# A change to a kernel

A Trainium2 kernel in raw Bass. Each change is traced through the code before it is run; then its result is given, and at the end why.

## The inputs

From the reference program:

~~~python
kernel_name = 'mk_flamingo_gated_d1_seqx_r8_08fc00'
~~~

The reference program's inputs, by name, type and shape:

~~~text
x: float32 [64, 128, 128]
ctx_768: float32 [64, 77, 96]
g_xattn: float32 [1]
g_ffn: float32 [1]
L0_xattn_Wq: float32 [128, 128]
L0_xattn_bq: float32 [128]
L0_xattn_Wk: float32 [96, 128]
L0_xattn_bk: float32 [128]
L0_xattn_Wv: float32 [96, 128]
L0_xattn_bv: float32 [128]
L0_xattn_Wo: float32 [128, 128]
L0_xattn_bo: float32 [128]
L0_ffn_router_w: float32 [32, 128]
L0_ffn_router_bias: float32 [32]
L0_ffn_gate_w: float32 [32, 128, 128]
L0_ffn_up_w: float32 [32, 128, 128]
L0_ffn_down_w: float32 [32, 128, 128]
L0_ffn_sgate_w: float32 [512, 128]
L0_ffn_sup_w: float32 [512, 128]
L0_ffn_sdown_w: float32 [128, 512]
~~~

## The kernel

This version passes the check below. Parts that the changes do not touch are left out, as marked.

~~~python
from contextlib import ExitStack
import concourse.bass as bass
from concourse import mybir
F32 = mybir.dt.float32
BF16 = mybir.dt.bfloat16
U32 = mybir.dt.uint32
I32 = mybir.dt.int32
ALU = mybir.AluOpType
ACT = mybir.ActivationFunctionType
AX_X = mybir.AxisListType.X
B, T, D = 64, 128, 128
NKV, CKV = 77, 96
NH = 16
HD = D // NH
CLAMP = 10000.0
EPS = 1e-5
E, H = 32, 128
TOPK = 4
HS = 512
NS = HS // 128
TOKENS = B * T
CHUNKS = B // 4
EARLY = 1
MID = 10
ROW = D + 2
STRIDE = TOKENS + 128
DUMMY = E * STRIDE
XROWS = DUMMY + 128
TILES = 288
U3 = 18
X_PARTS = (2, 14, 16, 32)
TG = TILES // U3
EAT = 20
TW = EAT + U3 + 2
EW = 2 * H + D
PER = 2
DEEP = 3
FIRST, LAST, FULL = -2, 8, 12
UNIT_AT = (1, 5, 9, 13)
PADS_SP = 16
NOWHERE = 1 << 20
C_ID, C_TRI, C_ONE, C_IOTA, C_EOFF, C_T, C_DEST, C_STEP, C_PADD, C_P, C_MASK, C_IND, C_TIND, C_END = (
    0, 128, 256, 384, 416, 448, 466, 474, 478, 479, 480, 484, 492, 500)
W_Q, W_O, W_R, W_SG, W_SU, W_SD, W_END = 0, 128, 256, 288, 800, 1312, 1824
V_RB, V_BO, V_BQ, V_GX, V_GF, V_END = 0, 32, 160, 161, 162, 163
GH = 4
NG = NH // GH
GK = GH * NKV
CH = GK // 128
TAIL = GK - 128 * CH
FILLS = NG * CH // 4 + 1
GC = GH * HD + GH
GS = 4 * GC
def build(nc, x, ctxT, wkv, wts, vecs, consts, experts, out):
    x_rows = nc.dram_tensor("x_rows", (XROWS, ROW), F32).ap()
    y_rows = nc.dram_tensor("y_rows", (TOKENS * TOPK, D), F32).ap()
    tab_dram = nc.dram_tensor("tab_dram", (TG, TW), I32).ap()
    with ExitStack() as stack:
        def sb(name, shape, dt=F32):
            return stack.enter_context(nc.sbuf_tensor(name, shape, dt))
        def sem(name):
            return stack.enter_context(nc.semaphore(name))
        def sems(name, n=2):
            return [sem(f"{name}{i}") for i in range(n)]
        cst = sb("cst", [128, C_END])
# ... lines 66 to 103 left out
        mv2 = sb("mv2", [128, 2])
        lv2 = sb("lv2", [128, 1])
        rs2 = sb("rs2", [128, 1])
        payload = sb("payload", [128, 2, TOPK, ROW])
        lg = sb("lg", [128, E])
        top = sb("top", [128, 8])
        ntop = sb("ntop", [128, 1])
        idx = sb("idx", [128, 8], U32)
        onehot = sb("onehot", [128, TOPK, E], BF16)
        e4 = sb("e4", [128, TOPK])
        se4 = sb("se4", [128, 1])
        rse4 = sb("rse4", [128, 1])
        pos = sb("pos", [128, E])
        prod = sb("prod", [128, TOPK, E])
        slotf = sb("slotf", [128, TOPK])
        slot = sb("slot", [128, 2, TOPK], U32)
        two_steps = sb("two_steps", [128, TOPK], I32)
        cnt = sb("cnt", [128, E])
        cnti = sb("cnti", [128, E], I32)
        ntilei = sb("ntilei", [128, E], I32)
# ... lines 124 to 146 left out
        ps = stack.enter_context(nc.psum_tensor("ps", [128, 8, 512], F32))
# ... lines 148 to 152 left out
        s_x = sems("s_x", 4)
        s_zero, s_tg, s_eps, s_bq, s_b2g = (sem(n) for n in ("s_zero", "s_tg", "s_eps", "s_bq", "s_b2g"))
        s_tri, s_base0, s_dest0, s_pad = sem("s_tri"), sem("s_base0"), sem("s_dest0"), sem("s_pad")
        ctx_in, sent = sems("ctx_in"), sems("sent")
        names = (
            "st1_d mv1_d lv1_d rs1_d xc_d xn_d xnT_p xnT_d kv_p kv_d q_p q_d vt_p vt_d s_p mx_d mxc_d diff0_d "
            "diff1_d relu0_d relu1_d tails_d pt_p pt_d pv_p rden_d on_d oT_p oT_d y_p xb_d x1_d st2_d mv2_d "
            "lv2_d rs2_d x2_d copies_d x2T_p x2T_d x2Ta_d lg_p lg_d top_d ntop_d idx_d oh_d pre_p pos_d base_d "
            "prod_d slotf_d slot_d e4_d rse_d gate_d pidx_d ")
        S = {n: sem(n) for n in names.split()}
# ... lines 163 to 174 left out
        def need(eng, s, count):
            if not isinstance(count, int) or count > 0:
                eng.wait_ge(s, count)
        passed = sem("passed")
        half_d = sem("half_d")
        def need_first(eng, s, count):
            need(eng, s, count)
            if not isinstance(count, int):
                eng.sem_inc(passed, 1)
        def pipeline(eng, step):
            for i in range(FIRST, FULL):
                step(i, i % 2, lambda k, i=i: 0 <= i + k < B)
            with eng.Fori(FULL // 4, B // 4 - 1) as j:
                for u in range(4):
                    step(4 * j + u, u % 2, lambda k: True)
            for i in range(B - 4, B + LAST):
                step(i, i % 2, lambda k, i=i: 0 <= i + k < B)
        def upto(m, u, each, slots=2):
            return each * ((m - u) // slots) if isinstance(m, int) else each // slots * (m - u)
        def counts(eng, j, last=0, dma=False):
# ... lines 195 to 218 left out
        X_WAITS = {FIRST: (0,), 0: (1,), FULL - 1: (2, 3)}
        block = stack.enter_context(nc.Block())
        @block.sync
        def _(sp):
# ... lines 223 to 227 left out
            def load_ctx(m, u):
                sp.dma_start(ctx_sb[:, u, :], ctxT[:, bass.ds(m * NKV, NKV)]).then_inc(ctx_in[u], 16)
# ... lines 230 to 240 left out
            later = {0: lambda: load_x(2),
                     1: lambda: load_x(3),
                     B - 4: lambda: sp.dma_start(w[:, W_SG:], wts[:, W_SG:]).then_inc(s_moe, 16)}
            def step(i, u, has):
                if has(2) and not (isinstance(i, int) and i < 0):
                    need(sp, kv_p, i + 1)
                    load_ctx(i + 2, u)
                if isinstance(i, int) and i in later:
                    later[i]()
            pipeline(sp, step)
# ... lines 251 to 271 left out
                load_weights(es[u], u)
            sp.wait_ge(t_padded, 16 * (PADS_SP + 1))
            sp.wait_ge(t_padded2, 16 * (E - PADS_SP))
            for u in range(2):
                sp.wait_ge(sent[u], 64 * (B // 2))
            firsts = numbers(sp, tab_sb, 0, U3, XROWS - 128)
            for u in range(U3 // 2):
                load_rows(firsts[u], u)
# ... lines 280 to 306 left out
        @block.gpsimd
        def _(pool):
            pool.wait_ge(s_cst, 16)
            for v in range(2):
                nc.gpsimd.tensor_copy(payload[:, v, :, D:D + 1].rearrange("p k o -> p (k o)").bitcast(I32),
                                          cst[:, C_DEST + v * TOPK:C_DEST + (v + 1) * TOPK])
            nc.gpsimd.tensor_copy(two_steps[:, :], cst[:, C_STEP:C_STEP + TOPK]).then_inc(s_dest0, 1)
            nc.gpsimd.memset(pad[:, :], 0.0).then_inc(s_pad, 1)
            pool.wait_ge(s_pad, 1)
            nc.gpsimd.tensor_copy(pad[:, D:D + 1].bitcast(U32), cst[:, C_PADD:C_PADD + 1]).then_inc(s_pad, 2)
            pool.wait_ge(s_b2g, 1)
            pool.wait_ge(s_dest0, 1)
            def next_index(m, v):
                need(pool, sent[v], upto(m, v, 64))
                need_first(pool, pidx_d, m - 1)
                field = payload[:, v, :, D:D + 1].rearrange("p k o -> p (k o)").bitcast(I32)
                nc.gpsimd.tensor_tensor(field, field, two_steps[:, :], ALU.add).then_inc(pidx_d, 1)
            def centered(m, v):
                need(pool, rs1_d, m + 1)
                need(pool, xnT_p, m - 1)
                need_first(pool, xn_d, m)
                nc.gpsimd.tensor_tensor(xc[:, :], x_all[:, bass.ds(m * D, D)],
                                        mv1[:, v, 0:1].broadcast_to([128, D]), ALU.subtract).then_inc(xc_d, 1)
            def normed(m, v):
                need(pool, xc_d, m + 1)
                nc.gpsimd.tensor_tensor(xn[:, v, :], xc[:, :], rs1[:, v:v + 1].broadcast_to([128, D]),
                                        ALU.mult).then_inc(xn_d, 1)
            def biased(m):
                need(pool, xn_d, m + 1)
                xm = x_all[:, bass.ds(m * D, D)]
                nc.gpsimd.tensor_tensor(xm, xm, bias2[:, :], ALU.add).then_inc(xb_d, 1)
            def product(m):
                need(pool, pos_d, m + 1)
                nc.gpsimd.tensor_tensor(prod[:, :, :], onehot[:, :, :],
                                        pos[:, :].unsqueeze(1).broadcast_to([128, TOPK, E]),
                                        ALU.mult).then_inc(prod_d, 1)
            def scatter_rows(m, v):
                need(pool, pidx_d, m + 1)
                need(pool, copies_d, m + 1)
                need_first(pool, slot_d, m + 1)
                for k in range(TOPK):
                    nc.gpsimd.indirect_dma_start(
                        x_rows, bass.IndirectOffsetOnAxis(ap=slot[:, v, k:k + 1], axis=0),
                        payload[:, v, k, :], None).then_inc(sent[v], 16)
            def step(i, u, has):
                o = 1 - u
                if isinstance(i, int) and i in X_WAITS:
                    for q in X_WAITS[i]:
                        pool.wait_ge(s_x[q], 16)
                if has(-7):
                    product(i - 7)
                    next_index(i - 7, o)
                if has(2):
                    centered(i + 2, u)
                    normed(i + 2, u)
                if has(-2):
                    biased(i - 2)
                if has(-7):
                    scatter_rows(i - 7, o)
            pipeline(pool, step)
            pool.wait_ge(t_tab, 2)
            pool.dma_start(tab_dram, tab[0:TG, :]).then_inc(t_store, 16)
            pool.wait_ge(t_store, 16)
            pool.dma_start(tab_sb[:, :], tab_dram.rearrange("(o n) k -> o (n k)", o=1)).then_inc(t_load, 16)
            def scatter(n, u):
                need_first(pool, y_d[u % PER], n[u // PER + 3])
                nc.gpsimd.indirect_dma_start(
                    y_rows, bass.IndirectOffsetOnAxis(ap=xin[:, u, D:D + 1].bitcast(U32), axis=0), y_sb[:, u, :], None,
                    bounds_check=TOKENS * TOPK - 1, oob_is_err=False).then_inc(y_sent[u], 16)
            with pool.Fori(0, TG) as j:
                n = counts(pool, j, U3 // PER)
# ... lines 378 to 380 left out
        def _(act):
# ... lines 382 to 388 left out
            def deviation1(m, v):
                need(act, mv1_d, m + 1)
                need(act, xn_d, m - 1)
                nc.scalar.activation(lv1[:, v:v + 1], mv1[:, v, 1:2], ACT.Ln, bias=eps[:, :]).then_inc(lv1_d, 1)
            def scale1(m, v):
                need(act, lv1_d, m + 1)
                nc.scalar.activation(rs1[:, v:v + 1], lv1[:, v:v + 1], ACT.Exp, scale=-0.5).then_inc(rs1_d, 1)
            def evacuate_xnT(m, v):
                need(act, xnT_p, m + 1)
                need(act, q_p, m - 1)
                nc.scalar.copy(xnT[:, v, :], ps_f[:, 0:T]).then_inc(xnT_d, 1)
            def evacuate_q(m, v):
                need(act, q_p, m + 1)
                need(act, s_p, 2 * (m - 1))
                nc.scalar.activation(qT[:, v, :], ps_f[:, 0:T], ACT.Identity, bias=bq_s[:, :],
                                     scale=HD ** -0.5).then_inc(q_d, 1)
            def evacuate_v(m, v):
                need(act, vt_p, m + 1)
                need(act, pv_p, FILLS * (m - 1))
                nc.scalar.copy(vt[:, v, :, :, 0:GH * HD],
                               ps_f[:, 0:CH * D].rearrange("p (c g d) -> p c g d", c=CH, g=NG))
                for n in range(2):
                    rows = slice(64 * n, 64 * n + TAIL)
                    r = nc.scalar.copy(vtail[rows, v, :, n, 0:GH * HD],
                                       ps_f[rows, CH * D:(CH + 1) * D].rearrange(
                                           "p (g m d) -> p g m d", m=2, d=GH * HD)[:, :, n, :])
                r.then_inc(vt_d, 1)
            def relu(m, v, n):
                p = prob[:, v, 2 * n:2 * n + 2, 0:128 * CH]
                need(act, (diff0_d, diff1_d)[n], m + 1)
                nc.scalar.activation(p, p, ACT.Relu, scale=-1.0).then_inc((relu0_d, relu1_d)[n], 1)
            def relu_tails(m, v):
                need(act, diff0_d, m + 1)
                need(act, diff1_d, m + 1)
                need(act, pt_p, FILLS * (m - 1))
                nc.scalar.activation(ptail[:, v, :, 0:TAIL], prob[:, v, :, 128 * CH:GK], ACT.Relu,
                                     scale=-1.0).then_inc(tails_d, 1)
            def fill(m, f):
                n = 4 if f < FILLS - 1 else NG // 2
                need(act, pt_p, FILLS * m + f + 1)
                need(act, pv_p, FILLS * (m - 1) + f + 1)
                nc.scalar.activation(pT[:, f, 0:n, :].rearrange("p a b -> p (a b)"), ps_p[:, 0:n * T], ACT.Exp,
                                     scale=-1.0).then_inc(pt_d, 1)
            def evacuate_oT(m):
                need(act, oT_p, m + 1)
                need(act, y_p, m)
                nc.scalar.copy(oT[:, :], ps_b[:, 0:T]).then_inc(oT_d, 1)
            def deviation2(m):
                need(act, mv2_d, m + 1)
                need(act, x2_d, m)
                nc.scalar.activation(lv2[:, :], mv2[:, 1:2], ACT.Ln, bias=eps[:, :]).then_inc(lv2_d, 1)
                need(act, lv2_d, m + 1)
                nc.scalar.activation(rs2[:, :], lv2[:, :], ACT.Exp, scale=-0.5).then_inc(rs2_d, 1)
            def evacuate_x2T(m):
                need(act, x2T_p, m + 1)
                need(act, lg_p, m)
                nc.scalar.copy(x2T[:, :], ps_b[:, 0:T]).then_inc(x2T_d, 1)
                nc.scalar.copy(x2T_all[:, bass.ds(m * T, T)], ps_b[:, 0:T]).then_inc(x2Ta_d, 1)
            def copies(m, v):
                need(act, x2_d, m + 1)
                nc.scalar.copy(payload[:, v, 1:TOPK, 0:D],
                               payload[:, v, 0:1, 0:D].broadcast_to([128, TOPK - 1, D])).then_inc(copies_d, 1)
            def exponents(m):
                need(act, ntop_d, m + 1)
                need(act, gate_d, m)
                nc.scalar.activation(e4[:, :], top[:, 0:TOPK], ACT.Exp, bias=ntop[:, :],
                                     accum_out=se4[:, :]).then_inc(e4_d, 1)
            def step(i, u, has):
                o = 1 - u
                if has(-7):
                    evacuate_x2T(i - 7)
                    copies(i - 7, o)
                if has(-3):
                    relu(i - 3, o, 0)
                if has(0):
                    evacuate_xnT(i, u)
                if has(-4):
                    fill(i - 4, 2)
                if has(2):
                    deviation1(i + 2, u)
                if has(-7):
                    exponents(i - 7)
                if has(0):
                    evacuate_q(i, u)
                if has(2):
                    scale1(i + 2, u)
                if has(-2):
                    relu(i - 2, u, 1)
                if has(-3):
                    fill(i - 3, 0)
                if has(-6):
                    deviation2(i - 6)
                if has(-5):
                    evacuate_oT(i - 5)
                if has(-2):
                    evacuate_v(i - 2, u)
                if has(-3):
                    fill(i - 3, 1)
                    relu_tails(i - 3, o)
            pipeline(act, step)
            nc.scalar.preload_act_table(ACT.Silu)
            def ssilu(n, u):
# ... lines 491 to 525 left out
        def _(dve):
# ... lines 527 to 548 left out
            def statistics1(m, v):
                nc.vector.bn_stats(st1[:, v, :], x_all[:, bass.ds(m * D, D)]).then_inc(st1_d, 1)
            def moments1(m, v):
                need(dve, xn_d, m - 1)
                need_first(dve, st1_d, m + 1)
                nc.vector.bn_aggr(mv1[:, v, :], st1[:, v, :]).then_inc(mv1_d, 1)
            def masked(m, v):
                need(dve, kv_p, m + 1)
                need(dve, vt_p, m - 1)
                nc.vector.tensor_tensor(
                    kvbd[:, v, :, :, :],
                    ps_f[:, 0:2 * NKV].rearrange("p (n k) -> p n k", n=2).unsqueeze(2).broadcast_to(
                        [128, 2, GH, NKV]), mask, ALU.mult).then_inc(kv_d, 1)
            def maxima(m, n):
                need(dve, s_p, 2 * m + n + 1)
                nc.vector.reduce_max(mx[:, 2 * GH * n:2 * GH * (n + 1)].rearrange("p (g a) -> p g a", a=GH),
                                     ps[:, 2 * n:2 * n + 2, 0:GK].rearrange("p g (a k) -> p g a k", k=NKV),
                                     AX_X).then_inc(mx_d, 1)
            def clamped(m):
                need(dve, mx_d, 2 * m + 2)
                nc.vector.tensor_scalar(mxc[:, :], mx[:, :], -CLAMP, CLAMP, ALU.max, ALU.min).then_inc(mxc_d, 1)
            def difference(m, v, n):
                need(dve, mxc_d, m + 1)
                need(dve, pt_p, FILLS * (m - 1))
                nc.vector.scalar_tensor_tensor(
                    out=prob[:, v, 2 * n:2 * n + 2, :].rearrange("p g (a k) -> p g a k", a=GH),
                    in0=ps[:, 2 * n:2 * n + 2, 0:GK].rearrange("p g (a k) -> p g a k", k=NKV), scalar=-CLAMP,
                    in1=mxc[:, 2 * GH * n:2 * GH * (n + 1)].rearrange("p (g a) -> p g a", a=GH).unsqueeze(
                        3).broadcast_to([128, 2, GH, NKV]),
                    op0=ALU.max, op1=ALU.subtract).then_inc((diff0_d, diff1_d)[n], 1)
            def reciprocals(m):
                need(dve, pv_p, FILLS * (m + 1))
                nc.vector.reciprocal(rden[:, :].rearrange("p (g a) -> p g a", a=GH),
                                     ov[:, :, GH * HD:GC]).then_inc(rden_d, 1)
            def attended(m):
                need(dve, rden_d, m + 1)
                need(dve, oT_p, m)
                nc.vector.tensor_tensor(
                    o_sb[:, :].rearrange("p (g a d) -> p g a d", a=GH, d=HD),
                    ov[:, :, 0:GH * HD].rearrange("p g (a d) -> p g a d", a=GH),
                    rden[:, :].rearrange("p (g a) -> p g a", a=GH).unsqueeze(3).broadcast_to([128, NG, GH, HD]),
                    ALU.mult).then_inc(on_d, 1)
            def residual(m):
                xm = x_all[:, bass.ds(m * D, D)]
                need(dve, y_p, m + 1)
                need(dve, xb_d, m + 1)
                nc.vector.scalar_tensor_tensor(out=xm, in0=ps_b[:, 0:D], scalar=tg[:, 0:1], in1=xm,
                                               op0=ALU.mult, op1=ALU.add).then_inc(x1_d, 1)
            def statistics2(m):
                need_first(dve, x1_d, m + 1)
                nc.vector.bn_stats(st2[:, :], x_all[:, bass.ds(m * D, D)]).then_inc(st2_d, 1)
            def moments2(m):
                need_first(dve, st2_d, m + 1)
                nc.vector.bn_aggr(mv2[:, :], st2[:, :]).then_inc(mv2_d, 1)
            def normed2(m, v):
                need(dve, rs2_d, m + 1)
                need(dve, sent[v], upto(m, v, 64))
                nc.vector.tensor_scalar(payload[:, v, 0, 0:D], x_all[:, bass.ds(m * D, D)],
                                        mv2[:, 0:1], rs2[:, :], ALU.subtract, ALU.mult).then_inc(x2_d, 1)
            def logits(m):
                need(dve, lg_p, m + 1)
                nc.vector.tensor_tensor(lg[:, :], ps_b[:, 0:E], vec[:, V_RB:V_RB + E], ALU.add).then_inc(lg_d, 1)
            def largest(m):
                need(dve, lg_d, m + 1)
                need_first(dve, e4_d, m)
                nc.vector.max(top[:, :], lg[:, :]).then_inc(top_d, 1)
            def negated(m):
                need(dve, top_d, m + 1)
                nc.vector.tensor_scalar(ntop[:, :], top[:, 0:1], -1.0, None, ALU.mult).then_inc(ntop_d, 1)
            def indices(m):
                nc.vector.max_index(idx[:, :], top[:, :], lg[:, :]).then_inc(idx_d, 1)
            def chosen(m):
                need(dve, idx_d, m + 1)
                need(dve, pre_p, m)
                nc.vector.tensor_tensor(onehot[:, :, :], iota.unsqueeze(1).broadcast_to([128, TOPK, E]),
                                        idx[:, 0:TOPK].unsqueeze(2).broadcast_to([128, TOPK, E]),
                                        ALU.is_equal).then_inc(oh_d, 1)
            def positions(m, v):
                need(dve, pre_p, m + 1)
                need(dve, base_d, m)
                nc.vector.tensor_tensor(pos[:, :], ps_b[:, 0:E], base[:, v, :], ALU.add).then_inc(pos_d, 1)
                nc.vector.tensor_tensor(base[:, 1 - v, :], ps_b[:, E:2 * E], base[:, v, :],
                                        ALU.add).then_inc(base_d, 1)
            def inverse_sum(m):
                need(dve, e4_d, m + 1)
                nc.vector.reciprocal(rse4[:, :], se4[:, :]).then_inc(rse_d, 1)
            def gates(m, v):
                need(dve, rse_d, m + 1)
                nc.vector.tensor_scalar(payload[:, v, :, D + 1:ROW].rearrange("p k o -> p (k o)"), e4[:, :],
                                        rse4[:, :], tg[:, 1:2], ALU.mult, ALU.mult).then_inc(gate_d, 1)
            def slot_sums(m):
                need(dve, prod_d, m + 1)
                nc.vector.reduce_sum(slotf[:, :], prod[:, :, :], AX_X).then_inc(slotf_d, 1)
            def slots(m, v):
                need(dve, slotf_d, m + 1)
                nc.vector.tensor_copy(slot[:, v, :], slotf[:, :]).then_inc(slot_d, 1)
            def step(i, u, has):
                o = 1 - u
                if isinstance(i, int) and i in X_WAITS:
                    for q in X_WAITS[i]:
                        dve.wait_ge(s_x[q], 16)
                if has(-1):
                    masked(i - 1, o)
                if has(-2):
                    maxima(i - 2, 1)
                if has(-7):
                    logits(i - 7)
                if has(2):
                    statistics1(i + 2, u)
                if has(-7):
                    largest(i - 7)
                if has(2):
                    moments1(i + 2, u)
                if has(-7):
                    negated(i - 7)
                    indices(i - 7)
                if has(-2):
                    clamped(i - 2)
                if has(-7):
                    chosen(i - 7)
                if has(-2):
                    difference(i - 2, u, 1)
                if has(-6):
                    statistics2(i - 6)
                if has(-7):
                    positions(i - 7, o)
                    inverse_sum(i - 7)
                if has(-6):
                    moments2(i - 6)
                if has(-7):
                    gates(i - 7, o)
                    slot_sums(i - 7)
                if has(-4):
                    reciprocals(i - 4)
                if has(-7):
                    slots(i - 7, o)
                if has(-2):
                    difference(i - 2, u, 0)
                if has(-4):
                    attended(i - 4)
                if has(-5):
                    residual(i - 5)
                if has(-6):
                    normed2(i - 6, u)
                if has(-1):
                    maxima(i - 1, 0)
            pipeline(dve, step)
            def shared_hidden(n, u):
                need(dve, ssg_d, n + 1)
# ... lines 698 to 701 left out
            def take(c):
                for q in range(4):
                    xq = x_all[:, bass.ds((4 * c + q) * D, D)]
                    need(dve, sy_p, 16 * c + 12 + q + 1)
                    nc.vector.scalar_tensor_tensor(out=xq, in0=bank[4 + q][:, 0:D], scalar=tg[:, 1:2], in1=xq,
                                                   op0=ALU.mult, op1=ALU.add).then_inc(take_d, 1)
            steps = [0]
            def link(ins):
# ... lines 710 to 803 left out
        def _(pe):
# ... lines 805 to 808 left out
            pe.wait_ge(s_tri, 2)
            pe.wait_ge(s_zero, 3)
            def turn_x1(m, v):
                need(pe, kv_d, m)
                need(pe, xn_d, m + 1)
                nc.tensor.transpose(ps_f[:, 0:T], xn[:, v, :], ident).then_inc(xnT_p, 1)
            def queries(m, v):
                need(pe, xnT_d, m + 1)
                nc.tensor.matmul(ps_f[:, 0:T], w[:, W_Q:W_Q + D], xnT[:, v, :], start=True,
                                 stop=True).then_inc(q_p, 1)
            def keys_values(m, v):
                need(pe, ctx_in[v], upto(m, v, 16) + 16)
                need(pe, vt_d, m - 1)
                if isinstance(m, int):
                    pe.wait_ge(q_d, m + 1)
                for n in range(2):
                    r = nc.tensor.matmul(ps_f[:, n * NKV:(n + 1) * NKV], wkv_sb[:, n * D:(n + 1) * D], ctx_sb[:, v, :],
                                         start=True, stop=True)
                r.then_inc(kv_p, 1)
            def turn_v(m, v, asked):
                need(pe, kv_d, m + 1)
                if asked:
                    need(pe, q_d, m + 3)
                else:
                    need(pe, kv_d, B)
                    need(pe, vt_d, m)
                vbd = kvbd[:, v, 1, :, :].rearrange("p a k -> p (a k)")
                for c in range(CH):
                    nc.tensor.transpose(ps_f[:, c * D:(c + 1) * D], vbd[:, 128 * c:128 * (c + 1)], ident)
                nc.tensor.transpose(ps_f[0:TAIL, CH * D:(CH + 1) * D], vbd[:, 128 * CH:GK], ident)
                r = nc.tensor.matmul(ps_f[64:64 + TAIL, CH * D:(CH + 1) * D], vbd[:, 128 * CH:GK], ident,
                                     start=True, stop=True)
                r.then_inc(vt_p, 1)
            def scores(m, v):
                need(pe, q_d, m + 1)
                need(pe, kv_d, m + 1)
                need(pe, diff0_d, m)
                need(pe, diff1_d, m)
                for g in range(NG):
                    rows = slice(GH * HD * g, GH * HD * (g + 1))
                    r = nc.tensor.matmul(bank[g][:, 0:GK], qT[rows, v, :],
                                         kvbd[rows, v, 0, :, :].rearrange("p a k -> p (a k)"), start=True,
                                         stop=True)
                    if g % 2:
                        r.then_inc(s_p, 1)
# ... lines 854 to 883 left out
                r.then_inc(pv_p, 1)
            def turn_o(m):
                need(pe, on_d, m + 1)
                need(pe, base_d, m - 1)
                if isinstance(m, int):
                    need(pe, x1_d, m)
                nc.tensor.transpose(ps_b[:, 0:T], o_sb[:, :], ident).then_inc(oT_p, 1)
            def projected(m):
                need(pe, oT_d, m + 1)
                nc.tensor.matmul(ps_b[:, 0:D], oT[:, :], w[:, W_O:W_O + D], start=True, stop=True).then_inc(y_p, 1)
            def turn_x2(m, v, followed):
                need(pe, x2_d, m + 1)
                if followed:
                    need(pe, x1_d, m + 2)
                else:
                    need(pe, base_d, m)
                nc.tensor.transpose(ps_b[:, 0:T], payload[:, v, 0, 0:D], ident).then_inc(x2T_p, 1)
            def router(m):
                need(pe, x2T_d, m + 1)
                need(pe, x2Ta_d, m + 1)
                nc.tensor.matmul(ps_b[:, 0:E], x2T[:, :], w[:, W_R:W_R + E], start=True,
                                 stop=True).then_inc(lg_p, 1)
            def counted(m):
                need(pe, oh_d, m + 1)
                for n, lhs in enumerate((tri, ones)):
                    for k in range(TOPK):
                        r = nc.tensor.matmul(ps_b[:, n * E:(n + 1) * E], lhs[:, :], onehot[:, k, :],
                                             start=k == 0, stop=k == TOPK - 1)
                r.then_inc(pre_p, 1)
            def step(i, u, has):
                o = 1 - u
                if has(-4):
                    context(i - 4, u, 0)
                    turn(i - 4, u, 2)
                if has(-7):
                    router(i - 7)
                if has(0):
                    turn_x1(i, u)
                if has(-4):
                    context(i - 4, u, 1)
                if has(0):
                    queries(i, u)
                if has(-4):
                    context(i - 4, u, 2)
                if has(-7):
                    counted(i - 7)
                if has(-3):
                    turn(i - 3, o, 0)
                if has(-2):
                    turn_v(i - 2, u, has(0))
                if has(-5):
                    turn_o(i - 5)
                if has(-1):
                    scores(i - 1, o)
                if has(-5):
                    projected(i - 5)
                if has(-3):
                    turn(i - 3, o, 1)
                if has(0):
                    keys_values(i, u)
                if has(-6):
                    turn_x2(i - 6, u, has(-5))
            pipeline(pe, step)
            def shared_up(c, n, u):
                need(pe, ssg_d, n - 1)
                need(pe, hs_d, n - 1)
                for which, (at, bk) in enumerate(((W_SG, u % 2), (W_SU, 2 + u % 2))):
                    nc.tensor.matmul(bank[bk][:, :], w[:, at + 128 * u:at + 128 * (u + 1)],
                                     x2T_all[:, bass.ds(c * 512, 512)], start=True, stop=True).then_inc(sg_p, 1)
            def shared_down(n, u):
                need(pe, hs_d, n + 1)
# ... lines 955 to 1037 left out
def kernel(**inp):
# ... lines 1039 to 1047 left out
    consts = np.zeros((128, C_END), f)
# ... lines 1049 to 1051 left out
    consts[:, C_IOTA:C_IOTA + E] = np.arange(E)
    consts[:, C_EOFF:C_EOFF + E] = np.arange(E) * STRIDE
    consts[:, C_T:C_T + U3] = U3 * p[:, None] + np.arange(U3)
    for v in range(2):
        consts[:, C_DEST + v * TOPK:C_DEST + (v + 1) * TOPK] = p[:, None] * TOPK + np.arange(TOPK) + (v - 2) * T * TOPK
    consts[:, C_STEP:C_STEP + TOPK] = 2 * T * TOPK
    consts[:, C_PADD] = NOWHERE
    consts[:, C_P] = p
    consts[:, C_MASK:C_MASK + GH] = (p[:, None] // HD % GH == np.arange(GH))
# ... lines 1061 to 1084 left out
    aps = [nc.dram_tensor(f"in_{k}", v.shape, mybir.dt.from_np(v.dtype), kind="ExternalInput").ap()
           for k, v in ins.items()]
    out = nc.dram_tensor("out", (B, T, D), F32, kind="ExternalOutput").ap()
# ... lines 1088 to 1091 left out
~~~

## The check

Each version is built for the chip and then run in the instruction-level simulator with its race detector on. The run must end, and the outputs must be finite and agree with the reference within bounds. A version can fail by a data race, a semaphore race, a deadlock, NaN or inf, wrong values, a read of memory that it has not written, or a refusal by the build. The simulator fills memory that was never written with NaN and refuses most reads of bytes that still belong to an earlier tile.

## Change 1, to the kernel above

~~~diff
--- before.py
+++ after.py
@@ -35,12 +35,12 @@
 EW = 2 * H + D
 PER = 2
 DEEP = 3
-FIRST, LAST, FULL = -2, 8, 12
+FIRST, LAST, FULL, SETS = -2, 6, 12, 4
 UNIT_AT = (1, 5, 9, 13)
 PADS_SP = 16
 NOWHERE = 1 << 20
 C_ID, C_TRI, C_ONE, C_IOTA, C_EOFF, C_T, C_DEST, C_STEP, C_PADD, C_P, C_MASK, C_IND, C_TIND, C_END = (
-    0, 128, 256, 384, 416, 448, 466, 474, 478, 479, 480, 484, 492, 500)
+    0, 128, 256, 384, 416, 448, 466, 482, 486, 487, 488, 492, 500, 508)
 W_Q, W_O, W_R, W_SG, W_SU, W_SD, W_END = 0, 128, 256, 288, 800, 1312, 1824
 V_RB, V_BO, V_BQ, V_GX, V_GF, V_END = 0, 32, 160, 161, 162, 163
 GH = 4
@@ -104,7 +104,7 @@
         mv2 = sb("mv2", [128, 2])
         lv2 = sb("lv2", [128, 1])
         rs2 = sb("rs2", [128, 1])
-        payload = sb("payload", [128, 2, TOPK, ROW])
+        payload = sb("payload", [128, SETS, TOPK, ROW])
         lg = sb("lg", [128, E])
         top = sb("top", [128, 8])
         ntop = sb("ntop", [128, 1])
@@ -114,10 +114,10 @@
         se4 = sb("se4", [128, 1])
         rse4 = sb("rse4", [128, 1])
         pos = sb("pos", [128, E])
-        prod = sb("prod", [128, TOPK, E])
+        prod = sb("prod", [128, 2, TOPK, E])
         slotf = sb("slotf", [128, TOPK])
-        slot = sb("slot", [128, 2, TOPK], U32)
-        two_steps = sb("two_steps", [128, TOPK], I32)
+        slot = sb("slot", [128, SETS, TOPK], U32)
+        steps4 = sb("steps4", [128, TOPK], I32)
         cnt = sb("cnt", [128, E])
         cnti = sb("cnti", [128, E], I32)
         ntilei = sb("ntilei", [128, E], I32)
@@ -153,7 +153,7 @@
         s_x = sems("s_x", 4)
         s_zero, s_tg, s_eps, s_bq, s_b2g = (sem(n) for n in ("s_zero", "s_tg", "s_eps", "s_bq", "s_b2g"))
         s_tri, s_base0, s_dest0, s_pad = sem("s_tri"), sem("s_base0"), sem("s_dest0"), sem("s_pad")
-        ctx_in, sent = sems("ctx_in"), sems("sent")
+        ctx_in, sent = sems("ctx_in"), sems("sent", SETS)
         names = (
             "st1_d mv1_d lv1_d rs1_d xc_d xn_d xnT_p xnT_d kv_p kv_d q_p q_d vt_p vt_d s_p mx_d mxc_d diff0_d "
             "diff1_d relu0_d relu1_d tails_d pt_p pt_d pv_p rden_d on_d oT_p oT_d y_p xb_d x1_d st2_d mv2_d "
@@ -183,12 +183,12 @@
                 eng.sem_inc(passed, 1)
         def pipeline(eng, step):
             for i in range(FIRST, FULL):
-                step(i, i % 2, lambda k, i=i: 0 <= i + k < B)
+                step(i, i % 4, lambda k, i=i: 0 <= i + k < B)
             with eng.Fori(FULL // 4, B // 4 - 1) as j:
                 for u in range(4):
                     step(4 * j + u, u % 2, lambda k: True)
             for i in range(B - 4, B + LAST):
-                step(i, i % 2, lambda k, i=i: 0 <= i + k < B)
+                step(i, i % 4, lambda k, i=i: 0 <= i + k < B)
         def upto(m, u, each, slots=2):
             return each * ((m - u) // slots) if isinstance(m, int) else each // slots * (m - u)
         def counts(eng, j, last=0, dma=False):
@@ -244,7 +244,7 @@
             def step(i, u, has):
                 if has(2) and not (isinstance(i, int) and i < 0):
                     need(sp, kv_p, i + 1)
-                    load_ctx(i + 2, u)
+                    load_ctx(i + 2, u % 2)
                 if isinstance(i, int) and i in later:
                     later[i]()
             pipeline(sp, step)
@@ -272,8 +272,8 @@
                 load_weights(es[u], u)
             sp.wait_ge(t_padded, 16 * (PADS_SP + 1))
             sp.wait_ge(t_padded2, 16 * (E - PADS_SP))
-            for u in range(2):
-                sp.wait_ge(sent[u], 64 * (B // 2))
+            for u in range(SETS):
+                sp.wait_ge(sent[u], 64 * (B // SETS))
             firsts = numbers(sp, tab_sb, 0, U3, XROWS - 128)
             for u in range(U3 // 2):
                 load_rows(firsts[u], u)
@@ -307,20 +307,20 @@
         @block.gpsimd
         def _(pool):
             pool.wait_ge(s_cst, 16)
-            for v in range(2):
+            for v in range(SETS):
                 nc.gpsimd.tensor_copy(payload[:, v, :, D:D + 1].rearrange("p k o -> p (k o)").bitcast(I32),
                                           cst[:, C_DEST + v * TOPK:C_DEST + (v + 1) * TOPK])
-            nc.gpsimd.tensor_copy(two_steps[:, :], cst[:, C_STEP:C_STEP + TOPK]).then_inc(s_dest0, 1)
+            nc.gpsimd.tensor_copy(steps4[:, :], cst[:, C_STEP:C_STEP + TOPK]).then_inc(s_dest0, 1)
             nc.gpsimd.memset(pad[:, :], 0.0).then_inc(s_pad, 1)
             pool.wait_ge(s_pad, 1)
             nc.gpsimd.tensor_copy(pad[:, D:D + 1].bitcast(U32), cst[:, C_PADD:C_PADD + 1]).then_inc(s_pad, 2)
             pool.wait_ge(s_b2g, 1)
             pool.wait_ge(s_dest0, 1)
             def next_index(m, v):
-                need(pool, sent[v], upto(m, v, 64))
-                need_first(pool, pidx_d, m - 1)
+                need(pool, sent[v], upto(m, v, 64, SETS))
+                need_first(pool, pidx_d, m - 3)
                 field = payload[:, v, :, D:D + 1].rearrange("p k o -> p (k o)").bitcast(I32)
-                nc.gpsimd.tensor_tensor(field, field, two_steps[:, :], ALU.add).then_inc(pidx_d, 1)
+                nc.gpsimd.tensor_tensor(field, field, steps4[:, :], ALU.add).then_inc(pidx_d, 1)
             def centered(m, v):
                 need(pool, rs1_d, m + 1)
                 need(pool, xnT_p, m - 1)
@@ -335,9 +335,10 @@
                 need(pool, xn_d, m + 1)
                 xm = x_all[:, bass.ds(m * D, D)]
                 nc.gpsimd.tensor_tensor(xm, xm, bias2[:, :], ALU.add).then_inc(xb_d, 1)
-            def product(m):
+            def product(m, v):
                 need(pool, pos_d, m + 1)
-                nc.gpsimd.tensor_tensor(prod[:, :, :], onehot[:, :, :],
+                need(pool, slotf_d, m - 1)
+                nc.gpsimd.tensor_tensor(prod[:, v, :, :], onehot[:, :, :],
                                         pos[:, :].unsqueeze(1).broadcast_to([128, TOPK, E]),
                                         ALU.mult).then_inc(prod_d, 1)
             def scatter_rows(m, v):
@@ -349,20 +350,21 @@
                         x_rows, bass.IndirectOffsetOnAxis(ap=slot[:, v, k:k + 1], axis=0),
                         payload[:, v, k, :], None).then_inc(sent[v], 16)
             def step(i, u, has):
-                o = 1 - u
                 if isinstance(i, int) and i in X_WAITS:
                     for q in X_WAITS[i]:
                         pool.wait_ge(s_x[q], 16)
-                if has(-7):
-                    product(i - 7)
-                    next_index(i - 7, o)
+                if has(-5):
+                    product(i - 5, (u - 5) % 2)
                 if has(2):
-                    centered(i + 2, u)
-                    normed(i + 2, u)
-                if has(-2):
-                    biased(i - 2)
-                if has(-7):
-                    scatter_rows(i - 7, o)
+                    centered(i + 2, u % 2)
+                if has(-4):
+                    next_index(i - 4, (u - 4) % SETS)
+                if has(2):
+                    normed(i + 2, u % 2)
+                if has(-6):
+                    scatter_rows(i - 6, (u - 6) % SETS)
+                if has(-1):
+                    biased(i - 1)
             pipeline(pool, step)
             pool.wait_ge(t_tab, 2)
             pool.dma_start(tab_dram, tab[0:TG, :]).then_inc(t_store, 16)
@@ -437,6 +439,7 @@
                 need(act, mv2_d, m + 1)
                 need(act, x2_d, m)
                 nc.scalar.activation(lv2[:, :], mv2[:, 1:2], ACT.Ln, bias=eps[:, :]).then_inc(lv2_d, 1)
+            def scale2(m):
                 need(act, lv2_d, m + 1)
                 nc.scalar.activation(rs2[:, :], lv2[:, :], ACT.Exp, scale=-0.5).then_inc(rs2_d, 1)
             def evacuate_x2T(m):
@@ -454,37 +457,40 @@
                 nc.scalar.activation(e4[:, :], top[:, 0:TOPK], ACT.Exp, bias=ntop[:, :],
                                      accum_out=se4[:, :]).then_inc(e4_d, 1)
             def step(i, u, has):
-                o = 1 - u
-                if has(-7):
-                    evacuate_x2T(i - 7)
-                    copies(i - 7, o)
+                if has(0):
+                    evacuate_q(i, u % 2)
+                if has(-6):
+                    copies(i - 6, (u - 6) % SETS)
+                if has(-1):
+                    relu(i - 1, (u - 1) % 2, 0)
+                if has(-2):
+                    fill(i - 2, 0)
+                if has(-4):
+                    deviation2(i - 4)
+                if has(-1):
+                    evacuate_v(i - 1, (u - 1) % 2)
+                if has(-4):
+                    scale2(i - 4)
+                if has(-1):
+                    relu_tails(i - 1, (u - 1) % 2)
+                if has(2):
+                    deviation1(i + 2, u % 2)
+                if has(-2):
+                    fill(i - 2, 1)
+                if has(-4):
+                    evacuate_x2T(i - 4)
+                if has(2):
+                    scale1(i + 2, u % 2)
+                if has(-5):
+                    exponents(i - 5)
+                if has(-1):
+                    relu(i - 1, (u - 1) % 2, 1)
+                if has(-2):
+                    fill(i - 2, 2)
+                if has(1):
+                    evacuate_xnT(i + 1, (u + 1) % 2)
                 if has(-3):
-                    relu(i - 3, o, 0)
-                if has(0):
-                    evacuate_xnT(i, u)
-                if has(-4):
-                    fill(i - 4, 2)
-                if has(2):
-                    deviation1(i + 2, u)
-                if has(-7):
-                    exponents(i - 7)
-                if has(0):
-                    evacuate_q(i, u)
-                if has(2):
-                    scale1(i + 2, u)
-                if has(-2):
-                    relu(i - 2, u, 1)
-                if has(-3):
-                    fill(i - 3, 0)
-                if has(-6):
-                    deviation2(i - 6)
-                if has(-5):
-                    evacuate_oT(i - 5)
-                if has(-2):
-                    evacuate_v(i - 2, u)
-                if has(-3):
-                    fill(i - 3, 1)
-                    relu_tails(i - 3, o)
+                    evacuate_oT(i - 3)
             pipeline(act, step)
             nc.scalar.preload_act_table(ACT.Silu)
             def ssilu(n, u):
@@ -602,7 +608,7 @@
                 nc.vector.bn_aggr(mv2[:, :], st2[:, :]).then_inc(mv2_d, 1)
             def normed2(m, v):
                 need(dve, rs2_d, m + 1)
-                need(dve, sent[v], upto(m, v, 64))
+                need(dve, sent[v], upto(m, v, 64, SETS))
                 nc.vector.tensor_scalar(payload[:, v, 0, 0:D], x_all[:, bass.ds(m * D, D)],
                                         mv2[:, 0:1], rs2[:, :], ALU.subtract, ALU.mult).then_inc(x2_d, 1)
             def logits(m):
@@ -620,12 +626,14 @@
             def chosen(m):
                 need(dve, idx_d, m + 1)
                 need(dve, pre_p, m)
+                need(dve, prod_d, m)
                 nc.vector.tensor_tensor(onehot[:, :, :], iota.unsqueeze(1).broadcast_to([128, TOPK, E]),
                                         idx[:, 0:TOPK].unsqueeze(2).broadcast_to([128, TOPK, E]),
                                         ALU.is_equal).then_inc(oh_d, 1)
             def positions(m, v):
                 need(dve, pre_p, m + 1)
                 need(dve, base_d, m)
+                need(dve, prod_d, m)
                 nc.vector.tensor_tensor(pos[:, :], ps_b[:, 0:E], base[:, v, :], ALU.add).then_inc(pos_d, 1)
                 nc.vector.tensor_tensor(base[:, 1 - v, :], ps_b[:, E:2 * E], base[:, v, :],
                                         ALU.add).then_inc(base_d, 1)
@@ -636,62 +644,64 @@
                 need(dve, rse_d, m + 1)
                 nc.vector.tensor_scalar(payload[:, v, :, D + 1:ROW].rearrange("p k o -> p (k o)"), e4[:, :],
                                         rse4[:, :], tg[:, 1:2], ALU.mult, ALU.mult).then_inc(gate_d, 1)
-            def slot_sums(m):
+            def slot_sums(m, v):
                 need(dve, prod_d, m + 1)
-                nc.vector.reduce_sum(slotf[:, :], prod[:, :, :], AX_X).then_inc(slotf_d, 1)
+                nc.vector.reduce_sum(slotf[:, :], prod[:, v, :, :], AX_X).then_inc(slotf_d, 1)
             def slots(m, v):
                 need(dve, slotf_d, m + 1)
                 nc.vector.tensor_copy(slot[:, v, :], slotf[:, :]).then_inc(slot_d, 1)
             def step(i, u, has):
-                o = 1 - u
                 if isinstance(i, int) and i in X_WAITS:
                     for q in X_WAITS[i]:
                         dve.wait_ge(s_x[q], 16)
-                if has(-1):
-                    masked(i - 1, o)
+                if has(-5):
+                    negated(i - 5)
+                if has(-3):
+                    attended(i - 3)
+                if has(2):
+                    statistics1(i + 2, u % 2)
+                if has(-6):
+                    gates(i - 6, (u - 6) % SETS)
+                if has(2):
+                    moments1(i + 2, u % 2)
+                if has(-5):
+                    positions(i - 5, (u - 5) % 2)
+                if has(-4):
+                    normed2(i - 4, (u - 4) % SETS)
+                if has(0):
+                    maxima(i, 0)
+                if has(1):
+                    masked(i + 1, (u + 1) % 2)
+                if has(0):
+                    maxima(i, 1)
+                if has(-6):
+                    slot_sums(i - 6, (u - 6) % 2)
+                if has(0):
+                    clamped(i)
+                if has(-4):
+                    logits(i - 4)
+                if has(0):
+                    difference(i, u % 2, 1)
+                    difference(i, u % 2, 0)
+                if has(-6):
+                    slots(i - 6, (u - 6) % SETS)
+                if has(-4):
+                    largest(i - 4)
+                    need(dve, top_d, i - 3)
+                if has(-3):
+                    residual(i - 3)
+                if has(-4):
+                    indices(i - 4)
+                if has(-3):
+                    statistics2(i - 3)
                 if has(-2):
-                    maxima(i - 2, 1)
-                if has(-7):
-                    logits(i - 7)
-                if has(2):
-                    statistics1(i + 2, u)
-                if has(-7):
-                    largest(i - 7)
-                if has(2):
-                    moments1(i + 2, u)
-                if has(-7):
-                    negated(i - 7)
-                    indices(i - 7)
-                if has(-2):
-                    clamped(i - 2)
-                if has(-7):
-                    chosen(i - 7)
-                if has(-2):
-                    difference(i - 2, u, 1)
-                if has(-6):
-                    statistics2(i - 6)
-                if has(-7):
-                    positions(i - 7, o)
-                    inverse_sum(i - 7)
-                if has(-6):
-                    moments2(i - 6)
-                if has(-7):
-                    gates(i - 7, o)
-                    slot_sums(i - 7)
+                    reciprocals(i - 2)
+                if has(-3):
+                    moments2(i - 3)
+                if has(-5):
+                    inverse_sum(i - 5)
                 if has(-4):
-                    reciprocals(i - 4)
-                if has(-7):
-                    slots(i - 7, o)
-                if has(-2):
-                    difference(i - 2, u, 0)
-                if has(-4):
-                    attended(i - 4)
-                if has(-5):
-                    residual(i - 5)
-                if has(-6):
-                    normed2(i - 6, u)
-                if has(-1):
-                    maxima(i - 1, 0)
+                    chosen(i - 4)
             pipeline(dve, step)
             def shared_hidden(n, u):
                 need(dve, ssg_d, n + 1)
@@ -809,7 +819,7 @@
             pe.wait_ge(s_tri, 2)
             pe.wait_ge(s_zero, 3)
             def turn_x1(m, v):
-                need(pe, kv_d, m)
+                need(pe, kv_d, m + 1)
                 need(pe, xn_d, m + 1)
                 nc.tensor.transpose(ps_f[:, 0:T], xn[:, v, :], ident).then_inc(xnT_p, 1)
             def queries(m, v):
@@ -820,7 +830,7 @@
                 need(pe, ctx_in[v], upto(m, v, 16) + 16)
                 need(pe, vt_d, m - 1)
                 if isinstance(m, int):
-                    pe.wait_ge(q_d, m + 1)
+                    need(pe, q_d, m)
                 for n in range(2):
                     r = nc.tensor.matmul(ps_f[:, n * NKV:(n + 1) * NKV], wkv_sb[:, n * D:(n + 1) * D], ctx_sb[:, v, :],
                                          start=True, stop=True)
@@ -828,9 +838,8 @@
             def turn_v(m, v, asked):
                 need(pe, kv_d, m + 1)
                 if asked:
-                    need(pe, q_d, m + 3)
+                    need(pe, q_d, m + 2)
                 else:
-                    need(pe, kv_d, B)
                     need(pe, vt_d, m)
                 vbd = kvbd[:, v, 1, :, :].rearrange("p a k -> p (a k)")
                 for c in range(CH):
@@ -884,65 +893,61 @@
                 r.then_inc(pv_p, 1)
             def turn_o(m):
                 need(pe, on_d, m + 1)
-                need(pe, base_d, m - 1)
-                if isinstance(m, int):
-                    need(pe, x1_d, m)
+                need(pe, lg_d, m)
                 nc.tensor.transpose(ps_b[:, 0:T], o_sb[:, :], ident).then_inc(oT_p, 1)
             def projected(m):
                 need(pe, oT_d, m + 1)
                 nc.tensor.matmul(ps_b[:, 0:D], oT[:, :], w[:, W_O:W_O + D], start=True, stop=True).then_inc(y_p, 1)
-            def turn_x2(m, v, followed):
+            def turn_x2(m, v):
                 need(pe, x2_d, m + 1)
-                if followed:
-                    need(pe, x1_d, m + 2)
-                else:
-                    need(pe, base_d, m)
+                need(pe, base_d, m)
                 nc.tensor.transpose(ps_b[:, 0:T], payload[:, v, 0, 0:D], ident).then_inc(x2T_p, 1)
             def router(m):
                 need(pe, x2T_d, m + 1)
                 need(pe, x2Ta_d, m + 1)
                 nc.tensor.matmul(ps_b[:, 0:E], x2T[:, :], w[:, W_R:W_R + E], start=True,
                                  stop=True).then_inc(lg_p, 1)
-            def counted(m):
+            def counted(m, followed):
                 need(pe, oh_d, m + 1)
+                if followed:
+                    need(pe, x1_d, m + 2)
                 for n, lhs in enumerate((tri, ones)):
                     for k in range(TOPK):
                         r = nc.tensor.matmul(ps_b[:, n * E:(n + 1) * E], lhs[:, :], onehot[:, k, :],
                                              start=k == 0, stop=k == TOPK - 1)
                 r.then_inc(pre_p, 1)
             def step(i, u, has):
-                o = 1 - u
+                if has(-1):
+                    turn_v(i - 1, (u - 1) % 2, has(0))
+                if has(0):
+                    scores(i, u % 2)
+                if has(-5):
+                    counted(i - 5, has(-4))
+                if has(-2):
+                    turn(i - 2, u % 2, 1)
+                if has(1):
+                    keys_values(i + 1, (u + 1) % 2)
                 if has(-4):
-                    context(i - 4, u, 0)
-                    turn(i - 4, u, 2)
-                if has(-7):
-                    router(i - 7)
-                if has(0):
-                    turn_x1(i, u)
+                    turn_x2(i - 4, (u - 4) % SETS)
+                if has(-2):
+                    context(i - 2, u % 2, 0)
+                    turn(i - 2, u % 2, 2)
                 if has(-4):
-                    context(i - 4, u, 1)
-                if has(0):
-                    queries(i, u)
-                if has(-4):
-                    context(i - 4, u, 2)
-                if has(-7):
-                    counted(i - 7)
+                    router(i - 4)
+                if has(1):
+                    turn_x1(i + 1, (u + 1) % 2)
+                if has(-2):
+                    context(i - 2, u % 2, 1)
                 if has(-3):
-                    turn(i - 3, o, 0)
+                    turn_o(i - 3)
+                if has(1):
+                    queries(i + 1, (u + 1) % 2)
                 if has(-2):
-                    turn_v(i - 2, u, has(0))
-                if has(-5):
-                    turn_o(i - 5)
+                    context(i - 2, u % 2, 2)
+                if has(-3):
+                    projected(i - 3)
                 if has(-1):
-                    scores(i - 1, o)
-                if has(-5):
-                    projected(i - 5)
-                if has(-3):
-                    turn(i - 3, o, 1)
-                if has(0):
-                    keys_values(i, u)
-                if has(-6):
-                    turn_x2(i - 6, u, has(-5))
+                    turn(i - 1, (u - 1) % 2, 0)
             pipeline(pe, step)
             def shared_up(c, n, u):
                 need(pe, ssg_d, n - 1)
@@ -1052,9 +1057,9 @@
     consts[:, C_IOTA:C_IOTA + E] = np.arange(E)
     consts[:, C_EOFF:C_EOFF + E] = np.arange(E) * STRIDE
     consts[:, C_T:C_T + U3] = U3 * p[:, None] + np.arange(U3)
-    for v in range(2):
-        consts[:, C_DEST + v * TOPK:C_DEST + (v + 1) * TOPK] = p[:, None] * TOPK + np.arange(TOPK) + (v - 2) * T * TOPK
-    consts[:, C_STEP:C_STEP + TOPK] = 2 * T * TOPK
+    for v in range(SETS):
+        consts[:, C_DEST + v * TOPK:C_DEST + (v + 1) * TOPK] = p[:, None] * TOPK + np.arange(TOPK) + (v - SETS) * T * TOPK
+    consts[:, C_STEP:C_STEP + TOPK] = SETS * T * TOPK
     consts[:, C_PADD] = NOWHERE
     consts[:, C_P] = p
     consts[:, C_MASK:C_MASK + GH] = (p[:, None] // HD % GH == np.arange(GH))
~~~

### Trace

**Step 1. Hunks in order.**
- Constants: `LAST` 8→6, new `SETS` = 4, `C_STEP`..`C_END` moved up by 8.
- `payload` and `slot` go from 2 to 4 sets. `prod` goes from 1 to 2. `two_steps` becomes `steps4`. `sent` becomes four semaphores.
- `pipeline`: prologue and epilogue pass `i % 4`. The `Fori` line stays as context.
- SP: `load_ctx(i + 2, u % 2)`, and the final wait runs over four `sent` semaphores.
- Pool: four destination fields, `upto(m, v, 64, SETS)`, `product` with a slot and a `slotf_d` wait, new order of the step.
- ACT: `scale2` split off, new order, `copies` on `(u - 6) % SETS`.
- DVE: `prod_d` waits in `chosen` and `positions`, new order, set indices from `u`.
- PE: changed waits for `ps_f` and `ps_b`, new order.
- Host: `C_DEST` for four sets, `C_STEP = SETS * T * TOPK`.

**Step 2. Constants and ends.** `C_DEST` starts at 466 and needs 4·4 = 16 columns, so `C_STEP` = 482, then 486, 487, 488, 492, 500, and 508 as the end. This agrees. The first `next_index` turns `(v - 4) * 512` into `v * 512`, the row base of batch v. The last epilogue step is i = 69, where `scatter_rows(63)` runs, and 69 is `B + LAST - 1`. `payload` grows by 4160 bytes a partition and the rest by little; the total cannot be formed from the printed lines. `steps4` is written before `s_dest0`, on which Pool waits.

**Step 3. `ps_f` order on PE.** Does `keys_values(i + 1)` overwrite values still needed? It waits `vt_d >= m - 1 = i`, hence for `evacuate_v(i - 1)`. In the loop `turn_v(i - 1)` waits `q_d >= i + 1`, which covers `evacuate_q(i)`. `turn_x1(i + 1)` waits `kv_d >= i + 2`, so `masked(i + 1)` has read the bank, and `queries` waits `xnT_d`. These waits close `ps_f`.

**Step 4. `ps_b` order.** On `ps_b`, step i begins with `counted(i - 5, ...)`, which waits `x1_d >= i - 3`, so `residual(i - 4)` has read the projection. `turn_x2(i - 4)` waits `base_d >= i - 4`, so `positions(i - 5)` is finished. `router` waits for both evacuations. `turn_o(i - 3)` waits `lg_d >= i - 3`, so `logits(i - 4)` is finished. `projected` waits `oT_d`. The chain is complete.

**Step 5. The router's buffers.** `onehot` is rewritten by `chosen(m)` after `pre_p >= m` and `prod_d >= m`, so both readers of batch m - 1 have finished. `pos` is rewritten after `prod_d >= m`. `prod[:, v]` is rewritten after `slotf_d >= m - 1`, which is the sum of batch m - 2. `exponents(m)` waits `gate_d >= m`, which protects `e4` and `se4`. All are ordered.

**Step 6. Which set does each access use?** In the prologue `u = i % 4`. At i = 10, `normed2(6, (2 - 4) % 4)` writes set 2. `scatter_rows(5)` at i = 11 uses `(3 - 6) % 4` = 1. So batches 0 to 5 have been scattered from sets 0, 1, 2, 3, 0, 1. Each scatter adds 4·16 = 64, which leaves `sent` heading for 128, 128, 64, 64.

The loop line is `step(4 * j + u, u % 2, lambda k: True)`. It gives the step only 0, 1, 0, 1, whereas the new step functions take `u` modulo 4. Within the loop `(u - 4) % SETS` is therefore 0 or 1, and `(u - 6) % SETS` is 2 or 3.

**Step 7. First trip, j = 3.** 
- i = 12, u = 0: `gates(6)`, `slots(6)`, `copies(6)` and `scatter_rows(6)` use set 2, which is right. `normed2(8)` and `next_index(8)` use set 0 and wait `16 * (8 - 0)` = 128, which is right.
- i = 13, u = 1: batch 7 uses set 3, batch 9 uses set 1 with wait `16 * (9 - 1)` = 128. This is right as well.
- i = 14, u = 2, but the step gets 0: `copies(8)` and `gates(8)` take `(0 - 6) % 4` = 2, while batch 8 was normalised into set 0.

**Step 8. Is the write to set 2 at i = 14 ordered against the scatter of batch 6?** `scatter_rows(6, 2)` at i = 12 starts four indirect DMAs that read `payload[:, 2, k, :]` and raise `sent[2]` from 64 to 128. The Trainium skill's DMA page states that only the full completion increment shows that a DMA's data has landed; issuing these DMAs does not order later compute writes after them.

On ACT, `copies(8, 2)` waits only `x2_d >= 9`, met by `normed2(8)` at i = 12, and writes `payload[:, 2, 1:TOPK, 0:D]`. On DVE, `gates(8, 2)` waits only `rse_d >= 9` and writes `payload[:, 2, :, D + 1:ROW]`. The last waits for `sent[2]` were by `normed2(6, 2)` and `next_index(6, 2)`, both for `upto(6, 2, 64, 4)` = 64, which is batch 2's scatter. Neither asks for 128. In the loop every printed wait on `sent` uses v = 0 or 1. So no chain through Pool or DVE carries the completion of batch 6's DMAs to ACT or DVE. The writes overlap the bytes that the DMAs read: a data race.

**Step 9. Are those writes reached?** `gates(8)` needs `inverse_sum(8)` at i = 13, which follows `exponents(8)` on ACT at i = 13 and `negated(8)` on DVE at i = 13. None depends on a later wrong set. `gates` stands before `normed2` in DVE's step, and `copies` is second in ACT's. Both are reached.

**Step 10. What follows.** At i = 14 `next_index(10, 0)` waits `sent[0] >= 16 * (10 - 0)` = 160. The loop scatters only from sets 2 and 3, so `sent[0]` stays at 128. Pool, in order, never passes this wait, and `normed2(10, 0)` on DVE waits for the same value. A deadlock is certain if the run gets that far. Wrong values would also follow, as batch 8's rows are in set 0 while `copies` and `scatter_rows` use set 2.

**Step 11. Weighing.** The unchanged `u % 2` breaks the four-set rotation at the third step of the first loop trip. The unordered writes of `copies(8, 2)` and `gates(8, 2)` against batch 6's scatter do not need the stalled wait to pass, and no printed semaphore orders them. The hang shows only after all engines have stopped. The forecast is failure with a data race on `payload` set 2, with deadlock as the close alternative, should the detector count a DMA that has finished in time as ordered.

Verdict before the run: it fails with a data race (chance of passing: 2 in 100).

### Result

The version failed with a data race.

~~~text
RaceCondition: Single-core race (core 0)
WRITE(payload) without proper synchronization with prior op READ(payload) that updates sent2 to 96, but this WRITE only waited on sent2 >= 64. The prior op is SDMA packets on SWDGE queue 0 (qPoolDynamic) engines 0,1,2,3,4,5,6,7,8,9,10,11,12,13,14,15 (#25 on engine 0).
Prior Instruction I-1111 :  PL DMACopy out=[dt.float32@x_rows_set:[[130, 266368], [1, 130]]] in=[dt.float32@payload_set+1170:[[2080, 128], [1, 130]], dt.uint32@slot_set+9:[[16, 128], [1, 1]], R[Pool_last_index_1109]] queue=qPoolDynamic mode=Copy oob_is_err=True cce_op=AluOpType.bypass single_packet=False ant_dge_precooked=False  update:S[sent2]+=16
Current Instruction I-2289 : ACT TensorCopy wait:S[x2_d]>=R[Activation_tmp_2147] out=[dt.float32@payload_set+1170:[[2080, 128], [130, 3], [1, 128]]] in=[dt.float32@payload_set+1040:[[2080, 128], [0, 3], [1, 128]]]  update:S[copies_d]++1
~~~

## Trying a fix

Steps 6 to 8 found it: ACT I-2289 is `copies(8, 2)`, started by `u % 2` in the loop. I-1111 is batch 6's scatter of k = 1 from set 2, raising `sent2` to 96; the write is covered only to 64. The loop must pass `u`.

~~~diff
--- before.py
+++ after.py
@@ -187,5 +187,5 @@
             with eng.Fori(FULL // 4, B // 4 - 1) as j:
                 for u in range(4):
-                    step(4 * j + u, u % 2, lambda k: True)
+                    step(4 * j + u, u, lambda k: True)
             for i in range(B - 4, B + LAST):
                 step(i, i % 4, lambda k, i=i: 0 <= i + k < B)
~~~

`FULL` is 12, so `4 * j + u` is u modulo 4 and the loop continues the prologue's rotation. Batch 8 then stays in set 0, and `normed2(10, 2)` waits `sent[2] >= 128`. Two-set users reduce u modulo 2, and every set ends at 64 * 16. The printed waits of all five orders close without a cycle. What remains is a fault in the new order, in left-out `turn` or `context`, that this one hid. Chance of passing: 85 in 100.

The patched version passed the check.

The run bears out the cause and the forecast: the race is gone and no fault hidden behind it shows; the patched version was not run on a chip. The patch cures the fault, since each loop step now gets its slot modulo 4. It gives up none of the four sets or the new order. The forecast's doubt about `turn` and `context` rested on left-out lines. All five engines go through this one call, so no other place needs mending.

## Why change 1 failed

The rule, from the message and the Trainium skill's DMA page, is that a compute engine's write over bytes that a DMA reads needs a wait for a completion that comes after the read, as a rule that DMA's own full count. The wait may stand on the writing engine or on one that the write is ordered after.

In the first kernel the same line was sound: there were two sets chosen by parity, and `normed2` waited on the set that `copies` then wrote.

A chip could be harmed too, though not by the reported copy: `payload[:, 2, 0, 0:D]` still holds batch 6's row, so `copies(8, 2)` writes the values that are already there. `gates(8, 2)`, equally unordered, puts batch 8's gates where the scatter of batch 6 may still be reading. The wait that step 10 names could not be met on a chip either.

The trace in hindsight. Steps 6 to 8 decided it, and they hold.

Step 10 goes wrong in "Wrong values would also follow": `scatter_rows(8)` stands after `next_index(10, 0)` in Pool's step, so that scatter is never issued. The hang named there follows from the code but was not run. The patched version does not have it: `next_index(10)` uses set 2 and waits for 128.

The result settles step 11's doubt whether the detector would report the race before the hang. No deciding step rested on left-out lines.

To carry over. When a change raises the number of buffer sets that a step selects from its slot argument, check every call of the step, the hardware loop's included, for the new modulus. Then follow one batch from its first write to its scatter, to see that all of them use one set.
